# A change to a kernel

A Trainium2 kernel in raw Bass. Each change is traced through the code before it is run; then its result is given, and at the end why.

## The inputs

From the reference program:

~~~python
kernel_name = 'mk_macaron_d1_jaxref_r4_042ac3'
~~~

The reference program's inputs, by name, type and shape:

~~~text
L0_attn_x: float32 [8, 1024, 256]
L0_attn_Wq: float32 [256, 256]
L0_attn_bq: float32 [256]
L0_attn_Wk: float32 [256, 64]
L0_attn_bk: float32 [64]
L0_attn_Wv: float32 [256, 64]
L0_attn_bv: float32 [64]
L0_attn_Wc: float32 [64, 64]
L0_attn_We: float32 [64, 64]
L0_attn_Wo: float32 [256, 256]
L0_attn_bo: float32 [256]
L0_attn_gamma: float32 [256]
L0_attn_beta: float32 [256]
L0_ffn_W_r: float32 [256, 256]
L0_ffn_W_k: float32 [256, 256]
L0_ffn_W_v: float32 [256, 256]
L0_ffn_mu_r: float32 [256]
L0_ffn_mu_k: float32 [256]
~~~

## The kernel

This version passes the check below. Parts that the changes do not touch are left out, as marked.

~~~python
from contextlib import ExitStack
import concourse.bass as bass
from concourse import mybir
F32 = mybir.dt.float32
F32R = mybir.dt.float32r
ALU = mybir.AluOpType
ACT = mybir.ActivationFunctionType
P = 128
EPS_LN = 1e-5
EPS_DEN = 1e-6
def macaron_program(nc, x, Wq, bq, Wk, bk, Wv, bv, Wc, We, Wo, bo, gamma, beta, W_r, W_k, W_v, mu_r, mu_k, out):
    B, S, D = x.shape
    KV = Wk.shape[1]
    HD = 16
    J = KV // HD
    G = D // KV
    C = 32
    NC = P // C
    V1 = HD + 1
    VW = J * V1
    CI = D // P
    NB = B // 2
    NT = S // P
    STEPS = NB * NT
    assert D == CI * P and J * C == P and 2 * KV == P and STEPS % 2 == 0
    ctx = ExitStack()
    with ctx:
        def sb(name, *shape):
            return ctx.enter_context(nc.sbuf_tensor(name, list(shape), F32))
        def sbr(name, *shape):
            return ctx.enter_context(nc.sbuf_tensor(name, list(shape), F32R))
        def sem(name):
            return ctx.enter_context(nc.semaphore(name))
        wr_raw, wk_raw, wv_raw = (sb(f"{n}_raw", P, CI, D) for n in ("wr", "wk", "wv"))
        wrT, wkT, wvT = (sbr(f"{n}T", P, 2, CI, D) for n in ("wr", "wk", "wv"))
        w_full = sb("w_full", P, 3, CI, D)
        wo_s = sbr("wo_s", P, 2, CI, D)
        wq_raw = sb("wq_raw", P, CI, D)
# ... lines 39 to 45 left out
        bk1_rep, bv_rep = sb("bk1_rep", P, KV), sb("bv_rep", P, KV)
        bq_rep, bq1_rep = sb("bq_rep", P, D), sb("bq1_rep", P, G, KV)
        bo_rep, gamma_rep, beta_rep = sb("bo_rep", P, D), sb("gamma_rep", P, D), sb("beta_rep", P, D)
        mur, muk = sb("mur", P, CI), sb("muk", P, CI)
        ident = sb("ident", P, P)
        causal = sb("causal", P, C)
        vmask = sb("vmask", P, J, HD)
# ... lines 53 to 55 left out
        eps_ln, spacer = sb("eps_ln", P, 2), sb("spacer", P, 1)
# ... lines 57 to 60 left out
        def ffn_buffers(n):
            f = Ffn()
            f.stats, f.mv = sb(f"{n}_stats", P, 2, 6), sb(f"{n}_mv", P, 2, 2)
            f.veps, f.rstd = sb(f"{n}_veps", P, 2), sb(f"{n}_rstd", P, 2)
            f.negm, f.nmr = sb(f"{n}_negm", P, 2), sb(f"{n}_nmr", P, 2)
            f.h = sb(f"{n}_h", P, 2, D)
            f.hT = sb(f"{n}_hT", P, CI, 2, P + 1)
            f.carry = sb(f"{n}_carry", P, NT + 1, CI, 2)
            f.d = sb(f"{n}_d", P, CI, 2, P)
            f.xk, f.xr = sb(f"{n}_xk", P, CI, 2, P), sb(f"{n}_xr", P, CI, 2, P)
            f.relu, f.ka = sb(f"{n}_relu", P, CI, 2, P), sb(f"{n}_ka", P, CI, 2, P)
            f.xk_s, f.xr_s, f.ka_s = (sbr(f"{n}_{v}_s", P, 2, CI, 2, P) for v in ("xk", "xr", "ka"))
            f.full = {"xk": f.xk, "xr": f.xr, "ka": f.ka}
            f.split = {"xk": f.xk_s, "xr": f.xr_s, "ka": f.ka_s}
            f.th, f.t1 = sb(f"{n}_th", P, 2, D), sb(f"{n}_t1", P, 2, D)
            f.s = {s: sem(f"{n}_{s}_done") for s in
                   ("stats", "mv", "veps", "rstd", "nmr", "h", "hTp", "hT", "edge", "d", "xk", "xr",
                    "xk_hi", "xk_lo", "xr_hi", "xr_lo", "kp", "relu", "ka", "ka_hi", "ka_lo", "rp", "th", "vp",
                    "t1", "y")}
            return f
        f1, f2 = ffn_buffers("f1"), ffn_buffers("f2")
# ... lines 82 to 86 left out
        a_veps, a_rstd, a_negm, a_nmr = (sb(f"a_{n}", P, 2) for n in ("veps", "rstd", "negm", "nmr"))
# ... lines 88 to 109 left out
        def psum(name):
            return ctx.enter_context(nc.psum_tensor(name, [P, 512], F32))
        bank_T, bank_K, bank_R, bank_V, bank_Q, bank_KV, bank_0, bank_1 = (
            psum(n) for n in ("bank_T", "bank_K", "bank_R", "bank_V", "bank_Q", "bank_KV", "bank_0", "bank_1"))
        psT = bank_T[:, :].rearrange("q (c p t) -> q c p t", c=CI, p=2)
        psK = bank_K[:, :].rearrange("q (c n) -> q c n", c=CI)
        psR = bank_R[:, :].rearrange("q (p d) -> q p d", p=2)
# ... lines 117 to 126 left out
        ffn_loaded, w_loaded = sem("ffn_loaded"), sem("w_loaded")
        x_loaded, stored = [sem("x_loaded0"), sem("x_loaded1")], [sem("stored0"), sem("stored1")]
        consts = sem("consts")
        mask_step = sem("mask_step")
        wT_done, w_full_done, w_hi_done, wk_lo_done, wrv_lo_done = (
            sem(n) for n in ("wT_done", "w_full_done", "w_hi_done", "wk_lo_done", "wrv_lo_done"))
        wo_split = sem("wo_split")
        setup_pe, setup_dve = sem("setup_pe"), sem("setup_dve")
        A = {n: sem(f"a_{n}_done") for n in (
# ... lines 136 to 141 left out
        ffn_loads, loads = [], []
        def row(v):
            return v.rearrange("(a c) -> a c", a=1)
        for dst, src in ((wk_raw, W_k), (wr_raw, W_r), (wv_raw, W_v)):
            ffn_loads.append((dst[:], src.rearrange("(o q) c -> q o c", q=P)))
        for dst, src in ((muk, mu_k), (mur, mu_r)):
            ffn_loads.append((dst[:], src.rearrange("(c q) -> q c", q=P)))
        for dst, src in ((kraw, Wk), (vraw, Wv)):
            loads.append((dst[:], src.rearrange("(o q) c -> q o c", q=P)))
        for dst, src in ((wc_sb, Wc), (we_sb, We)):
            loads.append((dst[:], src))
        for dst, src in ((bkc, bk), (bvc, bv)):
            loads.append((dst[:], src.rearrange("(q a) -> q a", a=1)))
        loads.append((wq_raw[:], Wq.rearrange("(o q) c -> q o c", q=P)))
        for dst, src in ((bq_rep, bq), (bo_rep, bo), (beta_rep, beta), (gamma_rep, gamma)):
# ... lines 157 to 162 left out
        FFN_ALL, W_ALL = 16 * len(ffn_loads), 16 * len(loads)
        LAST = STEPS - 1
        MAX_LAG = 5
        DVE_SETUP_STEPS = 8
        def run(eng, body, setups={}, max_lag=MAX_LAG):
            first = max_lag + 2 - max_lag % 2
            def iteration(i, u):
                def stage(work, lag, *args):
                    if has(i - lag):
                        work(i - lag, (u - lag) % 2, *args)
                body(stage)
            for i in range(first):
                if i in setups:
                    setups[i]()
                iteration(i, i % 2)
            with eng.Fori(first // 2, STEPS // 2) as m:
                for u in range(2):
                    iteration(m * 2 + u, u)
            for i in range(STEPS, STEPS + max_lag + 1):
                iteration(i, i % 2)
        def has(k):
            return not isinstance(k, int) or 0 <= k <= LAST
        def upto(k):
            return min(k, LAST) + 1 if isinstance(k, int) else k + 1
        block = ctx.enter_context(nc.Block())
        @block.sync
        def _(sp_eng):
            def load(k, q):
                sp_eng.dma_start(x_in[:, k % NT], x_dram[k // NT, k % NT]).then_inc(x_loaded[q], 16)
            load(0, 0)
            for dst, src in ffn_loads:
                sp_eng.dma_start(dst, src, allow_slow_non_contiguous=True).then_inc(ffn_loaded, 16)
            load(1, 1)
            for dst, src in loads:
                sp_eng.dma_start(dst, src, allow_slow_non_contiguous=True).then_inc(w_loaded, 16)
            def load_next(k, q):
                if has(k - 2):
                    sp_eng.wait_ge(f1.s["stats"], upto(k - 2))
                    load(k, q)
            def store(k, q):
                sp_eng.wait_ge(f2.s["y"], upto(k))
                sp_eng.dma_start(out_dram[k // NT, k % NT], x3[:, q]).then_inc(stored[q], 16)
            def body(stage):
                stage(load_next, 0)
                stage(store, 7)
            run(sp_eng, body, max_lag=7)
            for u in range(2):
                sp_eng.wait_ge(stored[u], 16 * (STEPS // 2))
        @block.tensor
        def _(pe):
# ... lines 213 to 221 left out
            def attention_weights():
                pe.wait_ge(w_loaded, W_ALL)
                for n, raw in enumerate((kraw, vraw)):
                    for ci in range(CI):
                        last = tr(bank_Q[0:KV, (n * CI + ci) * P:(n * CI + ci + 1) * P], raw[:, ci, :], ident[:])
                last.then_inc(setup_pe, 1)
                tr(bank_KV[0:KV, 0:KV], wc_sb[:], ident[0:KV, 0:KV]).then_inc(setup_pe, 1)
                pe.wait_ge(setup_dve, 2)
                mm(bank_0[0:KV, 0:KV], wcT[:], we_sb[:], start=True, stop=True).then_inc(setup_pe, 1)
                pe.wait_ge(setup_dve, 3)
                for ci in range(CI):
                    for n in range(2):
                        o = ci * 2 * KV + n * KV
                        last = mm(bank_1[:, o:o + KV], kvrawT[:, n, ci, :], wce[:], start=True, stop=True)
                last.then_inc(setup_pe, 1)
                for n, b in enumerate((bkc, bvc)):
                    last = mm(bank_KV[:, n * KV:(n + 1) * KV], b[:].broadcast_to([KV, P]), wce[:],
                              start=True, stop=True)
                last.then_inc(setup_pe, 1)
            def weights_split(n):
                pe.wait_ge(w_hi_done, n + 1)
                if n == 0:
                    pe.wait_ge(wk_lo_done, 1)
                else:
                    pe.wait_ge(wrv_lo_done, n)
            def products(out_of, lhs_of, rhs_of):
                terms = [(hl, hr, ci) for hl, hr in ((0, 0), (0, 1), (1, 0)) for ci in range(CI)]
                for n, (hl, hr, ci) in enumerate(terms):
                    last = mm(out_of, lhs_of(hl, ci), rhs_of(hr, ci), start=n == 0, stop=n == len(terms) - 1)
                return last
            def bank_free(evacuated, k):
                if has(k):
                    pe.wait_ge(evacuated, upto(k))
            def transposes(ps, src, done):
                for p in range(2):
                    for ci in range(CI):
                        last = tr(ps[:, ci, p, :], src[:, p, ci * P:(ci + 1) * P], ident[:])
                last.then_inc(done, 1)
            def ffn_T1(k, q):
                pe.wait_ge(f1.s["h"], upto(k))
                bank_free(A["hT_lo"], k - 2)
                transposes(psT, f1.h, f1.s["hTp"])
            def ffn_T2(k, q):
                pe.wait_ge(f2.s["h"], upto(k))
                bank_free(f1.s["hT"], k + 3)
                transposes(psT, f2.h, f2.s["hTp"])
            def ffn_K(k, q, f, other, other_k):
                pe.wait_ge(f.s["xk_hi"], upto(k))
                pe.wait_ge(f.s["xk_lo"], upto(k))
                bank_free(other.s["relu"], k + other_k)
                if f is f1 and isinstance(k, int) and k == 0:
                    weights_split(0)
                for co in range(CI):
                    last = products(psK[:, co, :], lambda h, ci: wkT[:, h, ci, co * P:(co + 1) * P],
                                    lambda h, ci: f.xk_s[:, h, ci].rearrange("q p t -> q (p t)"))
                last.then_inc(f.s["kp"], 1)
            def ffn_R(k, q, f, other, other_k):
                pe.wait_ge(f.s["xr_hi"], upto(k))
                pe.wait_ge(f.s["xr_lo"], upto(k))
                bank_free(other.s["th"], k + other_k)
                if f is f1 and isinstance(k, int) and k == 0:
                    weights_split(1)
                for p in range(2):
                    last = products(psR[:, p, :], lambda h, ci: f.xr_s[:, h, ci, p, :], lambda h, ci: wrT[:, h, ci, :])
                last.then_inc(f.s["rp"], 1)
            def ffn_V(k, q, f, other, other_k):
                pe.wait_ge(f.s["ka_hi"], upto(k))
                pe.wait_ge(f.s["ka_lo"], upto(k))
                bank_free(other.s["t1"], k + other_k)
                if f is f1 and isinstance(k, int) and k == 0:
                    weights_split(2)
                for p in range(2):
                    last = products(psV[:, p, :], lambda h, ci: f.ka_s[:, h, ci, p, :], lambda h, ci: wvT[:, h, ci, :])
                last.then_inc(f.s["vp"], 1)
            def attn_T(k, q):
                pe.wait_ge(A["h"], upto(k))
                bank_free(f2.s["hT"], k - 2)
                transposes(psT, h2, A["hTp"])
            def kvq_product(k, q):
                pe.wait_ge(A["hT"], upto(k))
                pe.wait_ge(A["hT_lo"], upto(k))
                if isinstance(k, int) and k == 0:
                    pe.wait_ge(setup_dve, DVE_SETUP_STEPS)
                bank_free(A["o0"], k - 1)
                bank_free(A["o1"], k - 1)
                for p in range(2):
                    last = products(psKVQ[p], lambda h, ci: h2T_s[:, h, ci, p, :], lambda h, ci: wkvq_s[:, h, ci, :])
                last.then_inc(A["kvqp"], 1)
            def q_transpose(k, q):
                pe.wait_ge(A["qT"], upto(k))
                for g in range(G):
                    last = tr(psQ[:, g, :], qt[:, g].rearrange("q p n -> q (p n)"), ident[:])
                last.then_inc(A["qTp"], 1)
            def k_transpose(k, q):
                pe.wait_ge(A["kf"], upto(k))
                pe.wait_ge(A["vaug"], upto(k))
                pe.wait_ge(A["yq"], upto(k))
                tr(psKT, kf[:].rearrange("q p n -> q (p n)"), ident[:]).then_inc(A["kTp"], 1)
# ... lines 320 to 363 left out
            def output_transpose(k, q):
                for p in range(2):
                    pe.wait_ge(A[f"o{p}"], upto(k))
                pe.wait_ge(A["A1"], upto(k))
                transposes(psOT, attn, A["oTp"])
# ... lines 369 to 376 left out
            def body(stage):
                stage(scores, 3, 0)
                stage(attend, 3, 1)
                stage(attend, 3, 0)
                stage(ffn_K, 4, f2, f1, 2)
                stage(output_transpose, 3)
                stage(attn_T, 2)
                stage(ffn_K, 1, f1, f2, -3)
                stage(output_product, 3)
                stage(kvq_product, 2)
                stage(ffn_R, 4, f2, f1, 2)
                stage(ffn_T1, 0)
                stage(v_spread, 2)
                stage(ffn_V, 4, f2, f1, 2)
                stage(k_transpose, 2)
                stage(ffn_R, 1, f1, f2, -3)
                stage(state_growth, 2)
                stage(q_transpose, 2)
                stage(ffn_T2, 3)
                stage(ffn_V, 1, f1, f2, -3)
                stage(scores, 2, 1)
            run(pe, body, {2: attention_weights})
        @block.scalar
        def _(act):
            activation = nc.scalar.activation
            def normalise(s, k, dst, src, rstd, nmr):
                act.wait_ge(s["nmr"], upto(k))
                for p in range(2):
                    last = activation(dst[:, p, :], src[:, p, :], ACT.Identity, bias=nmr[:, p:p + 1],
                                      scale=rstd[:, p:p + 1])
                last.then_inc(s["h"], 1)
            def normalise_x(k, q):
                normalise(f1.s, k, f1.h, x_in[:, k % NT], f1.rstd, f1.nmr)
            def normalise_x1(k, q):
                normalise(A, k, h2, x1[:, q], a_rstd, a_nmr)
            def normalise_x2(k, q):
                normalise(f2.s, k, f2.h, x2[:, q], f2.rstd, f2.nmr)
            def evacuate_hT(k, q, f):
                act.wait_ge(f.s["hTp"], upto(k))
                activation(f.hT[:, :, :, 1:], psT, ACT.Copy).then_inc(f.s["hT"], 1)
            def evacuate_h2T(k, q):
                act.wait_ge(A["hTp"], upto(k))
                activation(h2T_s[:, 0], psT, ACT.Copy).then_inc(A["hT"], 1)
            def high(k, q, f, name):
                act.wait_ge(f.s[name], upto(k))
                activation(f.split[name][:, 0], f.full[name][:], ACT.Copy).then_inc(f.s[f"{name}_hi"], 1)
            def k_relu(k, q, f):
                act.wait_ge(f.s["kp"], upto(k))
                activation(f.relu[:].rearrange("q c p t -> q (c p t)"), bank_K[:, :], ACT.Relu).then_inc(f.s["relu"], 1)
            def k_square(k, q, f):
                act.wait_ge(f.s["relu"], upto(k))
                activation(f.ka[:], f.relu[:], ACT.Square).then_inc(f.s["ka"], 1)
            def r_tanh(k, q, f):
                act.wait_ge(f.s["rp"], upto(k))
                activation(f.th[:], psR, ACT.Tanh, scale=0.5).then_inc(f.s["th"], 1)
            def exp_k(k, q):
                act.wait_ge(A["yk"], upto(k))
                activation(ek[:], yk[:], ACT.Exp, bias=-1.0).then_inc(A["ek"], 1)
            def evacuate_q(k, q):
                act.wait_ge(A["qTp"], upto(k))
                activation(qf[:, q].rearrange("q c g t -> q g c t"), psQ.rearrange("q g (c t) -> q g c t", c=NC),
                           ACT.Copy).then_inc(A["qf"], 1)
            def exp_q(k, q):
                act.wait_ge(A["yq"], upto(k))
                activation(eq[:], yq[:], ACT.Exp, bias=-1.0).then_inc(A["eq"], 1)
            def block_diagonal_k(k, q):
                act.wait_ge(A["kTp"], upto(k))
                for j in range(J):
                    last = activation(kbd[:, :, j, :], psKT.rearrange("q (c s) -> q c s", c=NC), ACT.Identity,
                                      scale=kmask[:, j:j + 1])
                last.then_inc(A["kbd"], 1)
            def output_high(k, q):
                act.wait_ge(A["oTp"], upto(k))
                activation(attnT_s[:, 0], psOT, ACT.Copy).then_inc(A["oT_hi"], 1)
            def body(stage):
                stage(k_relu, 2, f1)
                stage(k_square, 2, f1)
                stage(high, 2, f1, "ka")
                stage(exp_k, 3)
                stage(evacuate_hT, 1, f1)
                stage(r_tanh, 5, f2)
                stage(exp_q, 3)
                stage(block_diagonal_k, 3)
                stage(normalise_x2, 4)
                stage(evacuate_q, 3)
                stage(evacuate_hT, 4, f2)
                stage(r_tanh, 2, f1)
                stage(high, 4, f2, "xk")
                stage(high, 1, f1, "xk")
                stage(normalise_x1, 2)
                stage(k_relu, 4, f2)
                stage(output_high, 3)
                stage(evacuate_h2T, 2)
                stage(high, 4, f2, "xr")
                stage(high, 1, f1, "xr")
                stage(normalise_x, 0)
                stage(k_square, 4, f2)
                stage(high, 4, f2, "ka")
            def ffn_weights():
                for n, split in enumerate((wkT, wrT, wvT)):
                    act.wait_ge(w_full_done, n + 1)
                    activation(split[:, 0], w_full[:, n], ACT.Copy).then_inc(w_hi_done, 1)
            def masks_there():
                act.wait_ge(consts, 3)
            run(act, body, {1: ffn_weights, 3: masks_there})
        @block.vector
        def _(dve):
            v = nc.vector
            def ffn_weights():
                for n, (bank, factor) in enumerate(((bank_K, 1.0), (bank_R, 1.0), (bank_V, 0.25))):
                    dve.wait_ge(wT_done, n + 1)
                    v.tensor_scalar(w_full[:, n].rearrange("q c d -> q (c d)"), bank[:, :], factor, None,
                                    ALU.mult).then_inc(w_full_done, 1)
                dve.wait_ge(consts, 2)
            def ffn_low_parts():
                for n, split in ((1, wrT), (2, wvT)):
                    dve.wait_ge(w_hi_done, n + 1)
                    v.tensor_tensor(split[:, 1], w_full[:, n], split[:, 0].bitcast(F32),
                                    ALU.subtract).then_inc(wrv_lo_done, 1)
            def attention_weights():
                dve.wait_ge(setup_pe, 1)
                v.tensor_copy(kvrawT[:].rearrange("q n c d -> q (n c d)"), bank_Q[0:KV, :]).then_inc(setup_dve, 1)
                dve.wait_ge(setup_pe, 2)
                v.tensor_copy(wcT[:], bank_KV[0:KV, 0:KV]).then_inc(setup_dve, 1)
                dve.wait_ge(setup_pe, 3)
                v.tensor_copy(wce[:], bank_0[0:KV, 0:KV]).then_inc(setup_dve, 1)
                dve.wait_ge(w_loaded, W_ALL)
                dve.wait_ge(consts, 3)
                for ci in range(CI):
                    v.tensor_copy(wkvq[:, ci, 2 * KV:].rearrange("q (g j f) -> q g j f", g=G, j=J),
                                  wq_raw[:, ci].rearrange("q (j g f) -> q g j f", j=J, g=G))
                v.tensor_scalar(bq1_rep[:].rearrange("q g (j f) -> q g j f", j=J),
                                bq_rep[:].rearrange("q (j g f) -> q g j f", j=J, g=G), 1.0, None, ALU.add)
                v.tensor_copy(spread[:], ident[:].rearrange("q (c s) -> q c s", c=NC).unsqueeze(2)
                              .broadcast_to([P, NC, J, C]))
                v.tensor_copy(vbd[:, :, :, :, HD].rearrange("q p c j -> q (p c) j"),
                              vmask[:, :, 0].unsqueeze(1).broadcast_to([P, 2 * NC, J])).then_inc(setup_dve, 1)
                dve.wait_ge(setup_pe, 4)
                v.tensor_copy(wkvq[:, :, 0:2 * KV], bank_1[:, 0:CI * 2 * KV].rearrange("q (c d) -> q c d", c=CI)
                              ).then_inc(setup_dve, 1)
                dve.wait_ge(setup_pe, 5)
                v.tensor_scalar(bk1_rep[:], bank_KV[:, 0:KV], 1.0, None, ALU.add)
                v.tensor_copy(bv_rep[:], bank_KV[:, KV:2 * KV]).then_inc(setup_dve, 1)
                dve.wait_ge(setup_dve, 5)
                v.tensor_copy(wkvq_s[:, 0], wkvq[:]).then_inc(setup_dve, 1)
                dve.wait_ge(setup_dve, 7)
                v.tensor_tensor(wkvq_s[:, 1], wkvq[:], wkvq_s[:, 0].bitcast(F32), ALU.subtract).then_inc(setup_dve, 1)
                dve.wait_ge(setup_dve, DVE_SETUP_STEPS)
            def output_weights():
                v.tensor_copy(wo_s[:, 0], wo_p[:]).then_inc(wo_split, 1)
                dve.wait_ge(wo_split, 1)
                v.tensor_tensor(wo_s[:, 1], wo_p[:], wo_s[:, 0].bitcast(F32), ALU.subtract).then_inc(wo_split, 1)
            def statistics(src, stats, mv, s, stats_name, mv_name, k):
                for p in range(2):
                    last = v.bn_stats(stats[:, p, :], src[:, p, :])
                last.then_inc(s[stats_name], 1)
                dve.wait_ge(s[stats_name], upto(k))
                v.memset(spacer[:], 0.0)
                for p in range(2):
                    last = v.bn_aggr(mv[:, p, :], stats[:, p, :])
                last.then_inc(s[mv_name], 1)
            def x_statistics(k, q):
                if has(k - 1):
                    dve.wait_ge(f1.s["nmr"], upto(k - 1))
                dve.wait_ge(x_loaded[q], 16 * (k // 2 + 1))
                statistics(x_in[:, k % NT], f1.stats, f1.mv, f1.s, "stats", "mv", k)
            def x1_statistics(k, q):
                dve.wait_ge(f1.s["y"], upto(k))
                statistics(x1[:, q], a_stats, a_mv, A, "stats", "mv", k)
            def x2_statistics(k, q):
                dve.wait_ge(A["x2"], upto(k))
                statistics(x2[:, q], f2.stats, f2.mv, f2.s, "stats", "mv", k)
            def difference(k, q, f):
                n = k % NT
                dve.wait_ge(f.s["hT"], upto(k))
                v.tensor_copy(f.hT[:, :, :, 0], f.carry[:, n]).then_inc(f.s["edge"], 1)
                v.tensor_copy(f.carry[:, n + 1], f.hT[:, :, :, P])
                dve.wait_ge(f.s["edge"], upto(k))
                v.tensor_tensor(f.d[:], f.hT[:, :, :, 1:], f.hT[:, :, :, 0:P], ALU.subtract).then_inc(f.s["d"], 1)
            def mix(k, q, f, name, mu):
                dve.wait_ge(f.s["d"], upto(k))
                for ci in range(CI):
                    last = v.scalar_tensor_tensor(out=f.full[name][:, ci], in0=f.d[:, ci], scalar=mu[:, ci:ci + 1],
                                                  in1=f.hT[:, ci, :, 0:P], op0=ALU.mult, op1=ALU.add)
                last.then_inc(f.s[name], 1)
            def low(k, q, f, name):
                dve.wait_ge(f.s[f"{name}_hi"], upto(k))
                v.tensor_tensor(f.split[name][:, 1], f.full[name][:], f.split[name][:, 0].bitcast(F32),
                                ALU.subtract).then_inc(f.s[f"{name}_lo"], 1)
            def gate(k, q, f):
                dve.wait_ge(f.s["th"], upto(k))
                dve.wait_ge(f.s["vp"], upto(k))
                v.scalar_tensor_tensor(out=f.t1[:], in0=f.th[:], scalar=1.0, in1=psV, op0=ALU.add,
                                       op1=ALU.mult).then_inc(f.s["t1"], 1)
            def k_bias(k, q):
                dve.wait_ge(A["kvqp"], upto(k))
                for p in range(2):
                    last = v.tensor_tensor(yk[:, p], psKVQ[p][:, 0:KV], bk1_rep[:], ALU.add)
                last.then_inc(A["yk"], 1)
# ... lines 576 to 582 left out
            def q_bias(k, q):
                dve.wait_ge(A["kvqp"], upto(k))
                for p in range(2):
                    last = v.tensor_tensor(yq[:, :, p, :], psKVQ[p][:, 2 * KV:].rearrange("q (g n) -> q g n", g=G),
                                           bq1_rep[:], ALU.add)
                last.then_inc(A["yq"], 1)
            def h2_low(k, q):
                dve.wait_ge(A["hT"], upto(k))
                v.tensor_tensor(h2T_s[:, 1], psT, h2T_s[:, 0].bitcast(F32), ALU.subtract).then_inc(A["hT_lo"], 1)
            def k_feature(k, q):
                dve.wait_ge(A["ek"], upto(k))
                v.scalar_tensor_tensor(out=kf[:], in0=yk[:], scalar=1.0, in1=ek[:], op0=ALU.max,
                                       op1=ALU.min).then_inc(A["kf"], 1)
            def q_feature(k, q):
                dve.wait_ge(A["eq"], upto(k))
                v.scalar_tensor_tensor(out=qt[:], in0=yq[:], scalar=1.0, in1=eq[:], op0=ALU.max,
                                       op1=ALU.min).then_inc(A["qT"], 1)
            def block_diagonal_v(k, q):
                dve.wait_ge(A["vbp"], upto(k))
                for p in range(2):
                    last = v.tensor_tensor(vbd[:, p, :, :, 0:HD], psVB[:, :, p].rearrange("q c (j d) -> q c j d", j=J),
                                           vmask[:].unsqueeze(1).broadcast_to([P, NC, J, HD]), ALU.mult)
                last.then_inc(A["vb"], 1)
            def mask_state(k, q):
                dve.wait_ge(A["Sp"], upto(k))
                v.tensor_tensor(sp[:], psS,
                                smask[:].rearrange("q j d -> q (j d)").unsqueeze(1).broadcast_to([P, NC, VW]),
                                ALU.mult).then_inc(A["sp"], 1)
            def causal_mask(k, q, p):
                dve.wait_ge(A[f"A{p}p"], upto(k))
                v.tensor_tensor(am[:, p].rearrange("q c g t -> q (c g) t"), psA[p].rearrange("q c g t -> q (c g) t"),
                                causal[:].unsqueeze(1).broadcast_to([P, NC * G, C]), ALU.mult).then_inc(A[f"A{p}"], 1)
# ... lines 615 to 625 left out
            def output_low(k, q):
                dve.wait_ge(A["oT_hi"], upto(k))
                v.tensor_tensor(attnT_s[:, 1], psOT, attnT_s[:, 0].bitcast(F32), ALU.subtract).then_inc(A["oT_lo"], 1)
            def attention_residual(k, q):
                dve.wait_ge(A["h2b"], upto(k))
                dve.wait_ge(A["wp"], upto(k))
                v.tensor_tensor(y[:], psW, h2b[:, q], ALU.add).then_inc(A["y"], 1)
            def y_statistics(k, q):
                dve.wait_ge(A["y"], upto(k))
                statistics(y, y_stats, y_mv, A, "ystats", "ymv", k)
# ... lines 636 to 649 left out
            def body(stage):
                stage(normalise_output, 4, 1)
                stage(normalise_output, 4, 0)
                stage(mix, 2, f1, "xr", mur)
                stage(mix, 5, f2, "xr", mur)
                stage(output_low, 4)
                stage(h2_low, 3)
                stage(x_statistics, 0)
                stage(attention_residual, 4)
                stage(y_statistics, 4)
                stage(centre_y, 4)
                stage(k_bias, 3)
                stage(v_bias, 3)
                stage(x2_sum, 4)
                stage(q_bias, 3)
                stage(x2_statistics, 4)
                stage(k_feature, 3)
                stage(gate, 5, f2)
                stage(block_diagonal_v, 3)
                stage(q_feature, 3)
                stage(low, 2, f1, "ka")
                stage(mask_state, 3)
                stage(difference, 1, f1)
                stage(mix, 1, f1, "xk", muk)
                stage(gate, 2, f1)
                stage(causal_mask, 3, 1)
                stage(mix, 4, f2, "xk", muk)
                stage(causal_mask, 3, 0)
                stage(x1_statistics, 2)
                stage(low, 4, f2, "xk")
            run(dve, body, {1: ffn_weights, 2: ffn_low_parts, 3: attention_weights, 4: output_weights})
        @block.gpsimd
        def _(pool):
            g_ = nc.gpsimd
            count = [0]
            def in_turn(ins):
                count[0] += 1
                ins.then_inc(mask_step, 1)
                pool.wait_ge(mask_step, count[0])
            def keep(t, base, pattern, channel):
                in_turn(g_.affine_select(out=t, in_=t, compare_op=ALU.is_ge, fill=0.0, base=base, pattern=pattern,
                                         channel_multiplier=channel))
# ... lines 692 to 697 left out
            for f in (f1, f2):
                in_turn(g_.memset(f.carry[:, 0], 0.0))
            g_.memset(st_carry[:, 0], 0.0).then_inc(consts, 1)
            pool.wait_ge(consts, 2)
            def ffn_weights():
                pool.wait_ge(w_hi_done, 1)
                g_.tensor_tensor(wkT[:, 1], w_full[:, 0], wkT[:, 0].bitcast(F32), ALU.subtract).then_inc(wk_lo_done, 1)
            def attention_masks():
                for t in (causal, vmask, smask, kmask):
                    in_turn(g_.memset(t[:], 1.0))
                for j in range(J):
                    keep(causal[j * C:(j + 1) * C], 0, [[1, C]], -1)
                keep(vmask[:], 0, [[-C, J], [0, HD]], 1)
                keep(vmask[:], C - 1, [[C, J], [0, HD]], -1)
                for p in range(2):
                    q = slice(p * KV, (p + 1) * KV)
                    keep(smask[q], 0, [[-HD, J], [0, V1]], 1)
                    keep(smask[q], HD - 1, [[HD, J], [0, V1]], -1)
                    keep(kmask[q], 0, [[-HD, J]], 1)
                    keep(kmask[q], HD - 1, [[HD, J]], -1)
                g_.memset(vaug[:, :, :, :, HD:], 1.0).then_inc(consts, 1)
                pool.wait_ge(consts, 3)
                pool.wait_ge(w_loaded, W_ALL)
            def inverse_deviation(s, names, mv, veps, rstd, k):
                g_.tensor_tensor(veps[:], mv[:, :, 1], eps_ln[:], ALU.add).then_inc(s[names[0]], 1)
                pool.wait_ge(s[names[0]], upto(k))
                g_.tensor_tensor(rstd[:], veps[:], neg_half[:], ALU.pow).then_inc(s[names[1]], 1)
            def norm_factors(s, mv, veps, rstd, negm, nmr, k):
# ... lines 726 to 728 left out
                pool.wait_ge(s["rstd"], upto(k))
                g_.tensor_tensor(nmr[:], negm[:], rstd[:], ALU.mult).then_inc(s["nmr"], 1)
            def x_factors(k, q):
                if has(k - 1):
                    pool.wait_ge(f1.s["h"], upto(k - 1))
                norm_factors(f1.s, f1.mv, f1.veps, f1.rstd, f1.negm, f1.nmr, k)
            def x1_factors(k, q):
                norm_factors(A, a_mv, a_veps, a_rstd, a_negm, a_nmr, k)
            def x2_factors(k, q):
                norm_factors(f2.s, f2.mv, f2.veps, f2.rstd, f2.negm, f2.nmr, k)
            def y_factors(k, q):
                pool.wait_ge(A["ymv"], upto(k))
                inverse_deviation(A, ("yveps", "yrstd"), y_mv, y_veps, y_rstd, k)
            def difference(k, q, f):
                n = k % NT
                pool.wait_ge(f.s["hT"], upto(k))
                g_.tensor_copy(f.hT[:, :, :, 0], f.carry[:, n]).then_inc(f.s["edge"], 1)
                g_.tensor_copy(f.carry[:, n + 1], f.hT[:, :, :, P])
                pool.wait_ge(f.s["edge"], upto(k))
                g_.tensor_tensor(f.d[:], f.hT[:, :, :, 1:], f.hT[:, :, :, 0:P], ALU.subtract).then_inc(f.s["d"], 1)
            def low(k, q, f, name):
                pool.wait_ge(f.s[f"{name}_hi"], upto(k))
                g_.tensor_tensor(f.split[name][:, 1], f.full[name][:], f.split[name][:, 0].bitcast(F32),
                                 ALU.subtract).then_inc(f.s[f"{name}_lo"], 1)
            def x1_sum(k, q):
                pool.wait_ge(f1.s["t1"], upto(k))
                g_.tensor_tensor(x1[:, q], x_in[:, k % NT], f1.t1[:], ALU.add).then_inc(f1.s["y"], 1)
            def x3_sum(k, q):
                if has(k - 2):
                    pool.wait_ge(stored[q], 16 * (k // 2))
                pool.wait_ge(f2.s["t1"], upto(k))
                g_.tensor_tensor(x3[:, q], x2[:, q], f2.t1[:], ALU.add).then_inc(f2.s["y"], 1)
            def h2_and_bo(k, q):
                pool.wait_ge(A["h"], upto(k))
                g_.tensor_tensor(h2b[:, q], h2[:], bo_rep[:].unsqueeze(1).broadcast_to([P, 2, D]),
                                 ALU.add).then_inc(A["h2b"], 1)
            def x1_and_beta(k, q):
                pool.wait_ge(f1.s["y"], upto(k))
                g_.tensor_tensor(x1b[:, q], x1[:, q], beta_rep[:].unsqueeze(1).broadcast_to([P, 2, D]),
                                 ALU.add).then_inc(A["x1b"], 1)
            def states(k, q):
                n = k % NT
                g_.tensor_copy(st[:, q, 0], st_carry[:, n]).then_inc(A["st0"], 1)
                pool.wait_ge(A["sp"], upto(k))
                pool.wait_ge(A["st0"], upto(k))
                g_.tensor_tensor(st[:, q, 1:], sp[:, 0:NC - 1],
                                 st[:, q, 0].unsqueeze(1).broadcast_to([P, NC - 1, VW]),
                                 ALU.add).then_inc(A["st"], 1)
                g_.tensor_tensor(st_carry[:, n + 1], sp[:, NC - 1], st[:, q, 0], ALU.add).then_inc(A["stc"], 1)
            def body(stage):
                stage(difference, 4, f2)
                stage(x1_sum, 2)
                stage(x_factors, 0)
                stage(x1_factors, 2)
                stage(low, 1, f1, "xk")
                stage(x3_sum, 5)
                stage(h2_and_bo, 2)
                stage(low, 1, f1, "xr")
                stage(low, 4, f2, "xr")
                stage(y_factors, 3)
                stage(low, 4, f2, "ka")
                stage(x1_and_beta, 2)
                stage(x2_factors, 3)
                stage(states, 2)
            run(pool, body, {1: ffn_weights, 2: attention_masks})
_INS = ['L0_attn_x', 'L0_attn_Wq', 'L0_attn_bq', 'L0_attn_Wk', 'L0_attn_bk', 'L0_attn_Wv', 'L0_attn_bv',
        'L0_attn_Wc', 'L0_attn_We', 'L0_attn_Wo', 'L0_attn_bo', 'L0_attn_gamma', 'L0_attn_beta',
        'L0_ffn_W_r', 'L0_ffn_W_k', 'L0_ffn_W_v', 'L0_ffn_mu_r', 'L0_ffn_mu_k']
def kernel(**inputs):
# ... lines 798 to 803 left out
    for name in _INS:
        a = _np.ascontiguousarray(inputs[name])
        arrays[f"in_{name}_dram"] = a
        args.append(nc.dram_tensor(f"in_{name}_dram", a.shape, _mybir.dt.from_np(a.dtype), kind="ExternalInput").ap())
    shape = inputs['L0_attn_x'].shape
    args.append(nc.dram_tensor("out_0_dram", shape, _mybir.dt.float32, kind="ExternalOutput").ap())
# ... lines 810 to 813 left out
~~~

## The check

Each version is built for the chip and then run in the instruction-level simulator with its race detector on. The run must end, and the outputs must be finite and agree with the reference within bounds. A version can fail by a data race, a semaphore race, a deadlock, NaN or inf, wrong values, a read of memory that it has not written, or a refusal by the build. The simulator fills memory that was never written with NaN and refuses most reads of bytes that still belong to an earlier tile.

## Change 1, to the kernel above

~~~diff
--- before.py
+++ after.py
@@ -32,7 +32,9 @@
         def sem(name):
             return ctx.enter_context(nc.semaphore(name))
         wr_raw, wk_raw, wv_raw = (sb(f"{n}_raw", P, CI, D) for n in ("wr", "wk", "wv"))
-        wrT, wkT, wvT = (sbr(f"{n}T", P, 2, CI, D) for n in ("wr", "wk", "wv"))
+        wrT, wkT = (sbr(f"{n}T", P, 2, 2, CI, D) for n in ("wr", "wk"))
+        wvT = sbr("wvT", P, 2, CI, D)
+        w_mixed = sb("w_mixed", P, 2, 2, CI, D)
         w_full = sb("w_full", P, 3, CI, D)
         wo_s = sbr("wo_s", P, 2, CI, D)
         wq_raw = sb("wq_raw", P, CI, D)
@@ -46,7 +48,7 @@
         bk1_rep, bv_rep = sb("bk1_rep", P, KV), sb("bv_rep", P, KV)
         bq_rep, bq1_rep = sb("bq_rep", P, D), sb("bq1_rep", P, G, KV)
         bo_rep, gamma_rep, beta_rep = sb("bo_rep", P, D), sb("gamma_rep", P, D), sb("beta_rep", P, D)
-        mur, muk = sb("mur", P, CI), sb("muk", P, CI)
+        mu, mu_left = sb("mu", P, 2, CI), sb("mu_left", P, 2, CI)
         ident = sb("ident", P, P)
         causal = sb("causal", P, C)
         vmask = sb("vmask", P, J, HD)
@@ -64,18 +66,14 @@
             f.veps, f.rstd = sb(f"{n}_veps", P, 2), sb(f"{n}_rstd", P, 2)
             f.negm, f.nmr = sb(f"{n}_negm", P, 2), sb(f"{n}_nmr", P, 2)
             f.h = sb(f"{n}_h", P, 2, D)
-            f.hT = sb(f"{n}_hT", P, CI, 2, P + 1)
-            f.carry = sb(f"{n}_carry", P, NT + 1, CI, 2)
-            f.d = sb(f"{n}_d", P, CI, 2, P)
-            f.xk, f.xr = sb(f"{n}_xk", P, CI, 2, P), sb(f"{n}_xr", P, CI, 2, P)
+            f.hs = sbr(f"{n}_hs", P, 2, CI, 2, P + 1)
+            f.carry = sb(f"{n}_carry", P, NT + 1, 2, CI, 2)
             f.relu, f.ka = sb(f"{n}_relu", P, CI, 2, P), sb(f"{n}_ka", P, CI, 2, P)
-            f.xk_s, f.xr_s, f.ka_s = (sbr(f"{n}_{v}_s", P, 2, CI, 2, P) for v in ("xk", "xr", "ka"))
-            f.full = {"xk": f.xk, "xr": f.xr, "ka": f.ka}
-            f.split = {"xk": f.xk_s, "xr": f.xr_s, "ka": f.ka_s}
+            f.ka_s = sbr(f"{n}_ka_s", P, 2, CI, 2, P)
+            f.full, f.split = {"ka": f.ka}, {"ka": f.ka_s}
             f.th, f.t1 = sb(f"{n}_th", P, 2, D), sb(f"{n}_t1", P, 2, D)
             f.s = {s: sem(f"{n}_{s}_done") for s in
-                   ("stats", "mv", "veps", "rstd", "nmr", "h", "hTp", "hT", "edge", "d", "xk", "xr",
-                    "xk_hi", "xk_lo", "xr_hi", "xr_lo", "kp", "relu", "ka", "ka_hi", "ka_lo", "rp", "th", "vp",
+                   ("stats", "mv", "veps", "rstd", "nmr", "h", "hTp", "hT", "hT_lo", "edge", "kp", "relu", "ka", "ka_hi", "ka_lo", "rp", "th", "vp",
                     "t1", "y")}
             return f
         f1, f2 = ffn_buffers("f1"), ffn_buffers("f2")
@@ -128,8 +126,8 @@
         x_loaded, stored = [sem("x_loaded0"), sem("x_loaded1")], [sem("stored0"), sem("stored1")]
         consts = sem("consts")
         mask_step = sem("mask_step")
-        wT_done, w_full_done, w_hi_done, wk_lo_done, wrv_lo_done = (
-            sem(n) for n in ("wT_done", "w_full_done", "w_hi_done", "wk_lo_done", "wrv_lo_done"))
+        wT_done, w_raw_done, w_full_done, w_hi_done, w_lo_done = (
+            sem(n) for n in ("wT_done", "w_raw_done", "w_full_done", "w_hi_done", "w_lo_done"))
         wo_split = sem("wo_split")
         setup_pe, setup_dve = sem("setup_pe"), sem("setup_dve")
         A = {n: sem(f"a_{n}_done") for n in (
@@ -144,8 +142,8 @@
             return v.rearrange("(a c) -> a c", a=1)
         for dst, src in ((wk_raw, W_k), (wr_raw, W_r), (wv_raw, W_v)):
             ffn_loads.append((dst[:], src.rearrange("(o q) c -> q o c", q=P)))
-        for dst, src in ((muk, mu_k), (mur, mu_r)):
-            ffn_loads.append((dst[:], src.rearrange("(c q) -> q c", q=P)))
+        for n, src in enumerate((mu_k, mu_r)):
+            ffn_loads.append((mu[:, n], src.rearrange("(c q) -> q c", q=P)))
         for dst, src in ((kraw, Wk), (vraw, Wv)):
             loads.append((dst[:], src.rearrange("(o q) c -> q o c", q=P)))
         for dst, src in ((wc_sb, Wc), (we_sb, We)):
@@ -240,10 +238,7 @@
                 last.then_inc(setup_pe, 1)
             def weights_split(n):
                 pe.wait_ge(w_hi_done, n + 1)
-                if n == 0:
-                    pe.wait_ge(wk_lo_done, 1)
-                else:
-                    pe.wait_ge(wrv_lo_done, n)
+                pe.wait_ge(w_lo_done, n + 1)
             def products(out_of, lhs_of, rhs_of):
                 terms = [(hl, hr, ci) for hl, hr in ((0, 0), (0, 1), (1, 0)) for ci in range(CI)]
                 for n, (hl, hr, ci) in enumerate(terms):
@@ -257,32 +252,37 @@
                     for ci in range(CI):
                         last = tr(ps[:, ci, p, :], src[:, p, ci * P:(ci + 1) * P], ident[:])
                 last.then_inc(done, 1)
+            def mixed_terms(w, f):
+                return [(w[:, wl, which, ci], f.hs[:, hl, ci, :, which_at:which_at + P])
+                        for wl, hl in ((0, 0), (0, 1), (1, 0)) for which, which_at in ((0, 1), (1, 0))
+                        for ci in range(CI)]
             def ffn_T1(k, q):
                 pe.wait_ge(f1.s["h"], upto(k))
                 bank_free(A["hT_lo"], k - 2)
                 transposes(psT, f1.h, f1.s["hTp"])
             def ffn_T2(k, q):
                 pe.wait_ge(f2.s["h"], upto(k))
-                bank_free(f1.s["hT"], k + 3)
+                bank_free(f1.s["hT_lo"], k + 3)
                 transposes(psT, f2.h, f2.s["hTp"])
             def ffn_K(k, q, f, other, other_k):
-                pe.wait_ge(f.s["xk_hi"], upto(k))
-                pe.wait_ge(f.s["xk_lo"], upto(k))
+                pe.wait_ge(f.s["edge"], upto(k))
                 bank_free(other.s["relu"], k + other_k)
                 if f is f1 and isinstance(k, int) and k == 0:
                     weights_split(0)
+                terms = mixed_terms(wkT, f)
                 for co in range(CI):
-                    last = products(psK[:, co, :], lambda h, ci: wkT[:, h, ci, co * P:(co + 1) * P],
-                                    lambda h, ci: f.xk_s[:, h, ci].rearrange("q p t -> q (p t)"))
+                    for n, (w, h) in enumerate(terms):
+                        last = mm(psK[:, co, :].rearrange("q (p t) -> q p t", p=2), w[:, co * P:(co + 1) * P], h,
+                                  start=n == 0, stop=n == len(terms) - 1)
                 last.then_inc(f.s["kp"], 1)
             def ffn_R(k, q, f, other, other_k):
-                pe.wait_ge(f.s["xr_hi"], upto(k))
-                pe.wait_ge(f.s["xr_lo"], upto(k))
                 bank_free(other.s["th"], k + other_k)
                 if f is f1 and isinstance(k, int) and k == 0:
                     weights_split(1)
-                for p in range(2):
-                    last = products(psR[:, p, :], lambda h, ci: f.xr_s[:, h, ci, p, :], lambda h, ci: wrT[:, h, ci, :])
+                terms = mixed_terms(wrT, f)
+                for p in range(2):
+                    for n, (w, h) in enumerate(terms):
+                        last = mm(psR[:, p, :], h[:, p, :], w, start=n == 0, stop=n == len(terms) - 1)
                 last.then_inc(f.s["rp"], 1)
             def ffn_V(k, q, f, other, other_k):
                 pe.wait_ge(f.s["ka_hi"], upto(k))
@@ -295,7 +295,7 @@
                 last.then_inc(f.s["vp"], 1)
             def attn_T(k, q):
                 pe.wait_ge(A["h"], upto(k))
-                bank_free(f2.s["hT"], k - 2)
+                bank_free(f2.s["hT_lo"], k - 2)
                 transposes(psT, h2, A["hTp"])
             def kvq_product(k, q):
                 pe.wait_ge(A["hT"], upto(k))
@@ -413,7 +413,10 @@
                 normalise(f2.s, k, f2.h, x2[:, q], f2.rstd, f2.nmr)
             def evacuate_hT(k, q, f):
                 act.wait_ge(f.s["hTp"], upto(k))
-                activation(f.hT[:, :, :, 1:], psT, ACT.Copy).then_inc(f.s["hT"], 1)
+                if has(k - 1):
+                    act.wait_ge(f.s["kp"], upto(k - 1))
+                    act.wait_ge(f.s["rp"], upto(k - 1))
+                activation(f.hs[:, 0, :, :, 1:], psT, ACT.Copy).then_inc(f.s["hT"], 1)
             def evacuate_h2T(k, q):
                 act.wait_ge(A["hTp"], upto(k))
                 activation(h2T_s[:, 0], psT, ACT.Copy).then_inc(A["hT"], 1)
@@ -461,21 +464,20 @@
                 stage(evacuate_q, 3)
                 stage(evacuate_hT, 4, f2)
                 stage(r_tanh, 2, f1)
-                stage(high, 4, f2, "xk")
-                stage(high, 1, f1, "xk")
                 stage(normalise_x1, 2)
                 stage(k_relu, 4, f2)
                 stage(output_high, 3)
                 stage(evacuate_h2T, 2)
-                stage(high, 4, f2, "xr")
-                stage(high, 1, f1, "xr")
                 stage(normalise_x, 0)
                 stage(k_square, 4, f2)
                 stage(high, 4, f2, "ka")
             def ffn_weights():
-                for n, split in enumerate((wkT, wrT, wvT)):
-                    act.wait_ge(w_full_done, n + 1)
-                    activation(split[:, 0], w_full[:, n], ACT.Copy).then_inc(w_hi_done, 1)
+                act.wait_ge(w_full_done, 1)
+                activation(wkT[:, 0], w_mixed[:, 0], ACT.Copy).then_inc(w_hi_done, 1)
+                act.wait_ge(w_full_done, 2)
+                activation(wrT[:, 0], w_mixed[:, 1], ACT.Copy).then_inc(w_hi_done, 1)
+                act.wait_ge(w_full_done, 3)
+                activation(wvT[:, 0], w_full[:, 2], ACT.Copy).then_inc(w_hi_done, 1)
             def masks_there():
                 act.wait_ge(consts, 3)
             run(act, body, {1: ffn_weights, 3: masks_there})
@@ -483,16 +485,26 @@
         def _(dve):
             v = nc.vector
             def ffn_weights():
+                dve.wait_ge(ffn_loaded, FFN_ALL)
+                v.tensor_scalar(mu_left[:], mu[:], -1.0, 1.0, ALU.mult, ALU.add)
                 for n, (bank, factor) in enumerate(((bank_K, 1.0), (bank_R, 1.0), (bank_V, 0.25))):
                     dve.wait_ge(wT_done, n + 1)
                     v.tensor_scalar(w_full[:, n].rearrange("q c d -> q (c d)"), bank[:, :], factor, None,
-                                    ALU.mult).then_inc(w_full_done, 1)
+                                    ALU.mult).then_inc(w_raw_done, 1)
+                for n in range(2):
+                    dve.wait_ge(w_raw_done, n + 1)
+                    for which, m in enumerate((mu, mu_left)):
+                        for ci in range(CI):
+                            last = v.tensor_scalar(w_mixed[:, n, which, ci], w_full[:, n, ci], m[:, n, ci:ci + 1],
+                                                   None, ALU.mult)
+                    last.then_inc(w_full_done, 1)
+                dve.wait_ge(w_raw_done, 3)
+                v.memset(spacer[:], 0.0).then_inc(w_full_done, 1)
                 dve.wait_ge(consts, 2)
             def ffn_low_parts():
-                for n, split in ((1, wrT), (2, wvT)):
+                for n, split, full in ((0, wkT, w_mixed[:, 0]), (1, wrT, w_mixed[:, 1]), (2, wvT, w_full[:, 2])):
                     dve.wait_ge(w_hi_done, n + 1)
-                    v.tensor_tensor(split[:, 1], w_full[:, n], split[:, 0].bitcast(F32),
-                                    ALU.subtract).then_inc(wrv_lo_done, 1)
+                    v.tensor_tensor(split[:, 1], full, split[:, 0].bitcast(F32), ALU.subtract).then_inc(w_lo_done, 1)
             def attention_weights():
                 dve.wait_ge(setup_pe, 1)
                 v.tensor_copy(kvrawT[:].rearrange("q n c d -> q (n c d)"), bank_Q[0:KV, :]).then_inc(setup_dve, 1)
@@ -546,19 +558,15 @@
             def x2_statistics(k, q):
                 dve.wait_ge(A["x2"], upto(k))
                 statistics(x2[:, q], f2.stats, f2.mv, f2.s, "stats", "mv", k)
-            def difference(k, q, f):
+            def hT_low(k, q, f):
+                dve.wait_ge(f.s["hT"], upto(k))
+                v.tensor_tensor(f.hs[:, 1, :, :, 1:], psT, f.hs[:, 0, :, :, 1:].bitcast(F32),
+                                ALU.subtract).then_inc(f.s["hT_lo"], 1)
+            def edges(k, q, f):
                 n = k % NT
-                dve.wait_ge(f.s["hT"], upto(k))
-                v.tensor_copy(f.hT[:, :, :, 0], f.carry[:, n]).then_inc(f.s["edge"], 1)
-                v.tensor_copy(f.carry[:, n + 1], f.hT[:, :, :, P])
-                dve.wait_ge(f.s["edge"], upto(k))
-                v.tensor_tensor(f.d[:], f.hT[:, :, :, 1:], f.hT[:, :, :, 0:P], ALU.subtract).then_inc(f.s["d"], 1)
-            def mix(k, q, f, name, mu):
-                dve.wait_ge(f.s["d"], upto(k))
-                for ci in range(CI):
-                    last = v.scalar_tensor_tensor(out=f.full[name][:, ci], in0=f.d[:, ci], scalar=mu[:, ci:ci + 1],
-                                                  in1=f.hT[:, ci, :, 0:P], op0=ALU.mult, op1=ALU.add)
-                last.then_inc(f.s[name], 1)
+                v.tensor_copy(f.hs[:, :, :, :, 0], f.carry[:, n])
+                dve.wait_ge(f.s["hT_lo"], upto(k))
+                v.tensor_copy(f.carry[:, n + 1], f.hs[:, :, :, :, P].bitcast(F32)).then_inc(f.s["edge"], 1)
             def low(k, q, f, name):
                 dve.wait_ge(f.s[f"{name}_hi"], upto(k))
                 v.tensor_tensor(f.split[name][:, 1], f.full[name][:], f.split[name][:, 0].bitcast(F32),
@@ -650,8 +658,8 @@
             def body(stage):
                 stage(normalise_output, 4, 1)
                 stage(normalise_output, 4, 0)
-                stage(mix, 2, f1, "xr", mur)
-                stage(mix, 5, f2, "xr", mur)
+                stage(hT_low, 4, f2)
+                stage(edges, 4, f2)
                 stage(output_low, 4)
                 stage(h2_low, 3)
                 stage(x_statistics, 0)
@@ -669,14 +677,12 @@
                 stage(q_feature, 3)
                 stage(low, 2, f1, "ka")
                 stage(mask_state, 3)
-                stage(difference, 1, f1)
-                stage(mix, 1, f1, "xk", muk)
+                stage(hT_low, 1, f1)
+                stage(edges, 1, f1)
                 stage(gate, 2, f1)
                 stage(causal_mask, 3, 1)
-                stage(mix, 4, f2, "xk", muk)
                 stage(causal_mask, 3, 0)
                 stage(x1_statistics, 2)
-                stage(low, 4, f2, "xk")
             run(dve, body, {1: ffn_weights, 2: ffn_low_parts, 3: attention_weights, 4: output_weights})
         @block.gpsimd
         def _(pool):
@@ -699,9 +705,6 @@
                 in_turn(g_.memset(f.carry[:, 0], 0.0))
             g_.memset(st_carry[:, 0], 0.0).then_inc(consts, 1)
             pool.wait_ge(consts, 2)
-            def ffn_weights():
-                pool.wait_ge(w_hi_done, 1)
-                g_.tensor_tensor(wkT[:, 1], w_full[:, 0], wkT[:, 0].bitcast(F32), ALU.subtract).then_inc(wk_lo_done, 1)
             def attention_masks():
                 for t in (causal, vmask, smask, kmask):
                     in_turn(g_.memset(t[:], 1.0))
@@ -739,13 +742,6 @@
             def y_factors(k, q):
                 pool.wait_ge(A["ymv"], upto(k))
                 inverse_deviation(A, ("yveps", "yrstd"), y_mv, y_veps, y_rstd, k)
-            def difference(k, q, f):
-                n = k % NT
-                pool.wait_ge(f.s["hT"], upto(k))
-                g_.tensor_copy(f.hT[:, :, :, 0], f.carry[:, n]).then_inc(f.s["edge"], 1)
-                g_.tensor_copy(f.carry[:, n + 1], f.hT[:, :, :, P])
-                pool.wait_ge(f.s["edge"], upto(k))
-                g_.tensor_tensor(f.d[:], f.hT[:, :, :, 1:], f.hT[:, :, :, 0:P], ALU.subtract).then_inc(f.s["d"], 1)
             def low(k, q, f, name):
                 pool.wait_ge(f.s[f"{name}_hi"], upto(k))
                 g_.tensor_tensor(f.split[name][:, 1], f.full[name][:], f.split[name][:, 0].bitcast(F32),
@@ -776,21 +772,17 @@
                                  ALU.add).then_inc(A["st"], 1)
                 g_.tensor_tensor(st_carry[:, n + 1], sp[:, NC - 1], st[:, q, 0], ALU.add).then_inc(A["stc"], 1)
             def body(stage):
-                stage(difference, 4, f2)
                 stage(x1_sum, 2)
                 stage(x_factors, 0)
                 stage(x1_factors, 2)
-                stage(low, 1, f1, "xk")
                 stage(x3_sum, 5)
                 stage(h2_and_bo, 2)
-                stage(low, 1, f1, "xr")
-                stage(low, 4, f2, "xr")
                 stage(y_factors, 3)
                 stage(low, 4, f2, "ka")
                 stage(x1_and_beta, 2)
                 stage(x2_factors, 3)
                 stage(states, 2)
-            run(pool, body, {1: ffn_weights, 2: attention_masks})
+            run(pool, body, {2: attention_masks})
 _INS = ['L0_attn_x', 'L0_attn_Wq', 'L0_attn_bq', 'L0_attn_Wk', 'L0_attn_bk', 'L0_attn_Wv', 'L0_attn_bv',
         'L0_attn_Wc', 'L0_attn_We', 'L0_attn_Wo', 'L0_attn_bo', 'L0_attn_gamma', 'L0_attn_beta',
         'L0_ffn_W_r', 'L0_ffn_W_k', 'L0_ffn_W_v', 'L0_ffn_mu_r', 'L0_ffn_mu_k']
~~~

### Trace

1. Hunks in the diff's order.
- `wrT`, `wkT` gain a dimension for (mu, 1-mu); `w_mixed` is new; `wvT` keeps its shape.
- `mur`, `muk` become `mu[:, n]`, and `mu_left` is new.
- `f.hT`, `f.d`, `f.xk`, `f.xr` and their splits give way to `f.hs` (F32R, high/low, P+1 columns); `f.carry` doubles; semaphore `hT_lo` arrives and `d` and the xk/xr ones go.
- `w_raw_done` and `w_lo_done` replace `wk_lo_done` and `wrv_lo_done`; the mu loads are retargeted.
- PE: `weights_split`, `mixed_terms`, `ffn_K`, `ffn_R`; bank_T waits in `ffn_T2` and `attn_T` move from `hT` to `hT_lo`.
- ACT: `evacuate_hT` gains waits on `kp` and `rp`; four `high` stages go; weight copies change.
- DVE: weight mixing, `hT_low`, `edges`, and new stage positions at lags 4 and 1.
- Pool: `difference`, xk/xr `low` stages and `ffn_weights` go.

2. Space. `psT` fills 512 floats as CI*2*128, so CI = 2 and D = 256. Growth is 8 KiB for `w_mixed` and 4 KiB each for `wrT` and `wkT`. Per FFN, `hT`, `d`, `xk`, `xr` and two splits free 2064 + 6144 + 8192 bytes, against 4128 for `hs` and 16(NT+1) more for `carry`. Two FFNs free about 24 KiB less the small carry growth, more than the 16 KiB added, for the modest NT that these carry buffers allow. Space is not the issue.

3. Weight setup. `mu_left` is written on DVE with no increment of its own. Is it read stale as a scalar operand? Five `tensor_scalar` instructions stand between, and `dve.wait_ge(w_raw_done, n + 1)` waits on a later instruction of the same strict FIFO. The Trainium skill, VectorE page, says that one intervening DVE op or a semaphore removes the stale read. `w_full_done` reaches 1, 2 after each mixed pair, and 3 from the `spacer` memset after `w_raw_done` 3. ACT's `w_hi_done` 1..3 gates the low parts, and `w_lo_done` 1..3 gates PE. Each semaphore has one incrementing engine. The mu loads keep five entries, so `FFN_ALL` stays 80. This part holds.

4. Operands. `hT_low` reads one PSUM tensor and one SBUF tensor; its views have three free dimensions. `mixed_terms` gives 3*2*2 = 12 matmuls per group, with `start` on the first. Moving operand `h` is 2 by 128 = 512 columns after the weight slice of 128; output is one 2 KiB bank. For `ffn_R`, stationary `h[:, p, :]` has 128 columns and moving `w` 256. No illegal engine or memory appears.

5. Algebra: the current token at offset 1 uses `mu`, the previous at offset 0 uses `mu_left = 1 - mu`. The old form is hprev + mu*(hcur - hprev), the same value.

6. `ffn_R` has lost all its operand waits. Does it read early? `ffn_K` of the same k and f stands ahead of it on PE for both lags and waits `edge`, incremented after the carry copy, which itself waits `hT_lo`. The column-0 copy is earlier on the same DVE queue. Closed.

7. Is `carry[:, n]` read in `edges(k)` ordered after its write in `edges(k-1)`? `edge` k leads to `kp` for k-1, which `evacuate_hT(k)` awaits before `hT`, which `hT_low(k)` awaits. That chain, with the `rp` wait of `evacuate_hT(k)` for the reads of `ffn_R`, also guards overwriting column 0. For n = 0 the memsets are covered by `consts` 2 in DVE's setup 1. No race here, provided the chain can advance.

8. Can the chain advance? Bank_T first. On PE at iteration 3, `stage(ffn_T2, 3)` gives k = 0, and `bank_free(f1.s["hT_lo"], k + 3)` waits for `f1.hT_lo >= upto(3) = 4`. The fourth increment is `hT_low(3, f1)`, placed by `stage(hT_low, 1, f1)` in DVE iteration 4.

9. What stands ahead of it in DVE iteration 4? After `normalise_output` (lag 4) comes `stage(hT_low, 4, f2)`, with k = 0. It executes `dve.wait_ge(f.s["hT"], upto(0))`, so it needs `f2.hT >= 1`. That increment is `evacuate_hT(0, f2)` on ACT, which waits `f2.hTp >= 1`, and that comes from the `ffn_T2(0)` of step 8. The circle is: DVE waits for `f2.hT`, ACT for `f2.hTp`, PE for `f1.hT_lo`, and the producer of that fourth increment is later in the same DVE stream.

10. Could another instruction break the circle? `f1.hT_lo` is incremented only in `hT_low`; iterations 1, 2, 3 give 3. `f2.hT` is incremented only in `evacuate_hT`. In the old code `ffn_T2` waited for `f1.hT`, an ACT increment, and DVE had no lag-4 wait on `f2.hT` ahead of anything f1 needed for it. The swap to `hT_lo` together with the early position of `hT_low(…, 4, f2)` creates the cycle. It recurs for general i: `ffn_T2(i-3)` needs `hT_lo` for i, while DVE iteration i+1 asks for f2's i-3 first.

11. Does the step count matter? `upto(3)` is 4 if STEPS is at least 4. The sync engine's `run` has max_lag 7, so first = 8, and its trips i = 0..7 and `Fori(4, STEPS // 2)` only fit without repeated iterations for STEPS of at least 10. The value 4 is therefore the one in force.

12. The new ACT waits are tested too. `evacuate_hT(4, f1)` in ACT iteration 5 waits `f1.rp >= 4`, so `ffn_R(3, f1)`. That one has `bank_free(f2.s["th"], 0)`, needing `r_tanh(0, f2)`, which is lag 5, also ACT iteration 5 but after `evacuate_hT` in the body. This is a second closed cycle, one iteration later.

13. Early trips up to iteration 3: PE iteration 1 stalls in `weights_split(0)` for `w_lo_done`, which DVE gives in setup 2. DVE iteration 1 needs `f1.hT` 1 for `hT_low(0)`, and ACT has done its setup. Iteration 2's `evacuate_hT(1, f1)` needs `rp` 1, whose weights are then split. These advance.

14. Left-out parts of `attend`, `scores`, `normalise_output`, `output_product` and others cannot raise `f1.hT_lo` before DVE reaches its stage, as printed. Ranking: the bank_T cycle at DVE iteration 4 is met first and is certain on every schedule; the ACT cycle at iteration 5 stands behind it. No earlier race, bad read or refusal was found. The forecast is a deadlock.

Verdict before the run: it deadlocks (chance of passing: 2 in 100).

### Result

The version deadlocked.

~~~text
DeadlockException: Deadlock detected!
simulate(): machine quiescent with 19 timeline(s) still parked — deadlock:
  core 0 I-2664: parked on SemWait { wait: SyncWait { sync_type: semaphore, id: 170, ant_name: Some("a_yk_done"), wait_mode: sem_ge_imm, wait_value: Some(2), wait_reg: None }, receive_overhead_ns: 8 }
  core 0 I-3187: parked on SemWait { wait: SyncWait { sync_type: semaphore, id: 127, ant_name: Some("f2_hT_done"), wait_mode: sem_ge_imm, wait_value: Some(1), wait_reg: None }, receive_overhead_ns: 7 }
  core 0 I-4089: parked on SemWait { wait: SyncWait { sync_type: semaphore, id: 204, ant_name: Some("a_ymv_done"), wait_mode: sem_ge_imm, wait_value: Some(1), wait_reg: None }, receive_overhead_ns: 35 }
[cut]
~~~

## Trying a fix

The printed part of the cut message shows DVE at `f2_hT_done` 1, ACT's `exp_k(1)` at `a_yk_done` 2 and Pool's `y_factors(0)` at `a_ymv_done` 1. The circle is shorter than step 9's: `hT_low(0, f2)` in DVE iteration 4 stands ahead of `y_statistics(0)`, `k_bias(1)` and `x2_statistics(0)`. Without those statistics `x2_factors(0)`, `normalise_x2(0)`, `ffn_T2(0)` and `evacuate_hT(0, f2)` cannot run. The early `stage(hT_low, 4, f2)` set it off. A repair must place it after `x2_statistics` and, for step 8's `hT_lo` wait, after `hT_low(…, 1, f1)`; the old slot of f2's `mix` does both. Step 12's second circle needs `r_tanh(…, 5, f2)` ahead of `evacuate_hT(…, 1, f1)`.

~~~diff
--- before.py
+++ after.py
@@ -457,6 +457,6 @@
                 stage(high, 2, f1, "ka")
                 stage(exp_k, 3)
+                stage(r_tanh, 5, f2)
                 stage(evacuate_hT, 1, f1)
-                stage(r_tanh, 5, f2)
                 stage(exp_q, 3)
                 stage(block_diagonal_k, 3)
@@ -659,6 +659,4 @@
                 stage(normalise_output, 4, 1)
                 stage(normalise_output, 4, 0)
-                stage(hT_low, 4, f2)
-                stage(edges, 4, f2)
                 stage(output_low, 4)
                 stage(h2_low, 3)
@@ -682,4 +680,6 @@
                 stage(gate, 2, f1)
                 stage(causal_mask, 3, 1)
+                stage(hT_low, 4, f2)
+                stage(edges, 4, f2)
                 stage(causal_mask, 3, 0)
                 stage(x1_statistics, 2)
~~~

In iteration i, f2's low part now follows the x2 statistics and f1's `hT_lo`, and `r_tanh(i-5, f2)` needs only `ffn_R(i-5, f2)` of PE iteration i-1. `evacuate_hT(i-1, f1)` then waits for `ffn_R(i-2, f1)`, behind `k_transpose(i-3)`, which `exp_k` already feeds. Counts and space stay. The risk is a left-out wait in `v_spread`, or an ordering that Pool's removed `difference` gave; `ka_hi` in `low` still orders the f2 factors and states. A pass is likely. Chance of passing: 83 in 100.

The patched version passed the check.

The pass confirms that f2's `hT_low` and `edges` work in their new slot. It is a cure: the circular wait is gone and the whole change is kept. The `r_tanh` hunk was not run alone, so the run does not prove its need; the patched version was not run on a chip. Directly behind `stage(edges, 1, f1)` would also satisfy the printed waits.

## Why change 1 failed

The rule comes from the code: each engine's stream is in program order, and a parked wait blocks every stage behind it. A consumer may therefore not stand ahead of a stage that its producer needs, on its own queue or through another one.

The old kernel kept to this. f2's `difference` was on Pool, and DVE met f2's transposed data only through `mix`, late in the body at lag 4 or early at lag 5.

The same rule applies on ACT. The new `rp` wait in `evacuate_hT` may not stand ahead of the `r_tanh` of f2 that frees bank_R for that product. By the printed waits this is a second circle, not run by itself.

The Trainium skill's page on hangs names unsatisfiable waits as a cause, so a chip would hang too (not run).

The trace in hindsight. Steps 8 to 10 led to the right verdict and the right stage, `hT_low` for f2 on DVE, but by a longer circle than the one that parked.
- Step 4, "2 by 128 = 512 columns": the product is 256, and "output is one 2 KiB bank" should be 256 floats, 1 KiB.
- Step 9, "ACT for f2.hTp, PE for f1.hT_lo": ACT is parked earlier, in `exp_k(1)`. PE stops in its iteration 3 no later than `kvq_product(1)`, ahead of `ffn_T2(0)`: that stage waits for `A["hT_lo"]` 2 from `h2_low(1)`, which also stands behind `hT_low(0, f2)` in DVE iteration 4.
- Step 10, "The swap to `hT_lo` together with the early position": this holds for the bank_T circle, but the deadlock does not need the swap. The position alone deadlocks, through `k_bias(1)` and `x2_statistics(0)`.
- Step 14, "the bank_T cycle at DVE iteration 4 is met first": `ffn_T2(0)` waits for `f2.s["h"]` before its bank wait, and with Pool parked ahead of `x2_factors(0)` that never comes; PE stops before it reaches this stage.

Step 12's second circle recounts correctly (`rp` 4, `th` 1); the patched version lacks it, as `r_tanh` stands first. Step 9 passed over `normalise_output`, whose definition is left out; the parked `f2_hT_done` settles that DVE got past it.

To carry over. When a stage that consumes another engine's result is moved, or a stage gains a wait, in a software-pipelined body, list the stages behind it in that iteration and the later ones and check that its producer chain needs none of them, including the stages ahead of the producer on its own queue.
